# Causal sparsemax attention, residual layer normalisation and a top-two expert feed-forward layer

A Trainium2 kernel in raw Bass, and a series of changes to it. Each change is traced through the code, then its result is given.

`schedule` builds one list of items over eight batches, and in each pass s it interleaves scores for batch s + 1, attention for batch s, routing for batch s - 1, the experts of batch s - 2 and the projection of batch s + 2. Each engine's block walks that same list through `each` and runs its own part of every item, so waits on semaphores are what order the engines. Scores go through three rotating PSUM banks guarded by `s_ready` and `s_free`; the Vector engine keeps the eight largest of each strided chunk in `top`, and `thresholds` sorts them into the sparsemax threshold `tau`, with flagged rows repaired afterwards. Layer normalisation is split between Vector, Pool and Scalar, and the expert pipeline rotates three `hid` buffers counted by `hid_ready` and `down_done`. The estimates in `Order` decide only where items fall in the list.

## The inputs

The reference program's inputs, by name, type and shape:

~~~text
L0_attn_x: float32 [8, 512, 128]
L0_attn_w_attn: float32 [128, 384]
L0_attn_b_attn: float32 [384]
L0_attn_w_proj: float32 [128, 128]
L0_attn_b_proj: float32 [128]
L0_ffn_router_w: float32 [128, 8]
L0_ffn_expert_bias: float32 [8]
L0_ffn_w1: float32 [8, 128, 128]
L0_ffn_w2: float32 [8, 128, 128]
L0_ffn_w3: float32 [8, 128, 128]
L0_ffn_sw1: float32 [128, 128]
L0_ffn_sw2: float32 [128, 128]
L0_ffn_sw3: float32 [128, 128]
~~~

## The kernel

This version passes the check below. Parts that the changes do not touch are left out, as marked.

~~~python
import concourse.bass as bass
from concourse import mybir
from contextlib import ExitStack
F32 = mybir.dt.float32
BF16 = mybir.dt.bfloat16
I32 = mybir.dt.int32
ALU = mybir.AluOpType
ACT = mybir.ActivationFunctionType
AX = mybir.AxisListType.X
B, T, C = 8, 512, 128
H = 16
HD = C // H
P = 128
QT = T // P
NT = B * QT
NE = 8
PARTS = 3
KROWS = PARTS * PARTS * HD
KTAU = KROWS + PARTS
ROWSETS = H * QT
CH = 4
TOP = 8
NJ = NE + 1
HALF = T // 2
TILES = 2 * NJ
LAG = 2
SLACK = -0.1
EARLY = 3
TAU_LATENCY = 8
TRANSPOSED_WAIT = 0.5
RELU = 0.6
BEHIND = 2
NORM = 2
SORT = 13
ROUTE = 19
MASKED = -1e30
EPS = 1e-5
SBANKS = 3
NEWTON = 24
FEW = 3
CLOSE = 3e-6
JOBS = 40
SCALE = 1.0 / float(HD) ** 0.5
class Batch:
    def __init__(self, n):
        self.n, self.pair, self.p = n, n // 2, n % 2
BATCHES = [Batch(n) for n in range(B)]
def tiles_of_transposed(g):
    for j in range(4):
        yield 0, [(j, 0)]
    for j in range(4):
        yield 1, [(j, 1), (j, 3)]
    for j in (0, 2):
        yield 2, [(j, 2), (j + 1, 2)]
class Order:
    PE = dict(up=0.85, down=0.43, transposed=0.22, turn_out=0.9, turn_x1=0.9, logits=1.7, project_x=0.9,
              project_qk=0.85, project_v=1.7, project_y=1.7, turn_gates=0.2, count_short=0.1, turn_tau=0.2)
    DVE = dict(sort=22.5, residual=2.2, sum_out=2.2, flags=1.2, route=0.1, fix=1.3)
    SCORES_PE, SCORES_DVE = 0.054, 0.13
    SCORES_PE0, SCORES_DVE0 = 0.054, 0.27
    TIMES_V = (0.92, 0.92, 0.43)
    EXPERT_POOL = 1.48
    def __init__(self):
        self.items = []
        self.pe = self.dve = self.pool = self.act = 0.0
        self.relu = [0.0, 0.0]
        self.banks = [0.0] * SBANKS
        self.hidden = []
        self.batch, self.row = None, 0
        self.before_sort = ()
    def add(self, kind, b, *args):
        if b is None:
            return
        self.items.append((kind, b) + args)
        if kind == "scores":
            keys = args[0] % QT + 1
            self.pe = max(self.pe, self.banks[0]) + self.SCORES_PE * keys + self.SCORES_PE0
            self.dve = max(self.dve, self.pe) + self.SCORES_DVE * keys + self.SCORES_DVE0
            self.banks = self.banks[1:] + [self.dve]
            return
        if kind == "up":
            self.pool = max(self.pool, self.pe + 1.4) + self.EXPERT_POOL
            self.hidden.append(self.pool)
        elif kind == "down":
            self.pe = max(self.pe, self.hidden.pop(0))
        elif kind == "transposed":
            self.pe = max(self.pe, self.relu[0])
            self.act = max(self.act, self.pe + TRANSPOSED_WAIT) + RELU
            self.relu = [self.relu[1], self.act]
        elif kind == "times_v":
            self.pe += self.TIMES_V[args[1]]
        self.pe += self.PE.get(kind, 0.0)
        self.dve += self.DVE.get(kind, 0.0)
    def scores_of(self, b):
        self.batch, self.row = b, 0
    def scores(self, n=1):
        for _ in range(n):
            if self.batch and self.row < ROWSETS:
                self.add("scores", self.batch, self.row)
                self.row += 1
                if self.row == ROWSETS:
                    for _ in self.before_sort:
                        pass
                    self.add("sort", self.batch)
    def fill(self):
        ready = max(self.pe, self.relu[0]) + SLACK
        while self.batch and self.row < ROWSETS and self.banks[0] <= ready:
            self.scores()
            ready = max(self.pe, self.relu[0]) + SLACK
def schedule():
    def known(n):
        return BATCHES[n] if 0 <= n < B else None
    order = Order()
    add = order.add
    def project(b):
        yield add("project_x", b)
        yield add("project_qk", b, 0)
        yield add("project_qk", b, 1)
        yield add("project_v", b)
        add("second_parts", b)
        yield add("store_parts", b)
    def choose(b):
        yield add("turn_x1", b)
        yield None
        yield add("logits", b)
        yield None
        yield add("route", b, 0)
        add("route", b, 1)
        yield add("softmax", b)
        yield None
        for step in range(2, ROUTE):
            yield add("route", b, step)
        yield add("turn_gates", b)
    def experts(b):
        for j in range(TILES + LAG):
            if j < TILES:
                add("up", b, j)
            if j >= LAG:
                add("down", b, j - LAG)
            yield
    def attention(b):
        waiting = []
        n = 0
        for g in range(4):
            for block, parts in tiles_of_transposed(g):
                add("transposed", b, n, g, block, parts)
                n += 1
                if waiting and n - waiting[0][1] > BEHIND:
                    add("times_v", b, *waiting.pop(0)[0])
                if n % 10 in (4, 8, 0):
# ... lines 151 to 155 left out
    for _ in project(BATCHES[0]):
        pass
    add("load_stacks", BATCHES[0])
    for s in range(-1, B + 2):
        c, b, f, o, p = known(s + 1), known(s), known(s - 1), known(s - 2), known(s + 2)
        order.scores_of(c)
        if s != B:
            expert = experts(o)
        if o and s < B:
            while order.pe < order.dve - EARLY and next(expert, True) is None:
                pass
        add("count_short", b)
        order.pe = max(order.pe, order.dve)
        add("residual", f)
        add("flags", b)
        next(expert, None)
        add("fix", b)
        order.pe = max(order.pe, order.dve)
        add("turn_tau", b)
        tau_sent = order.pe + TAU_LATENCY
        for _ in expert:
            order.fill()
        add("scale_x1", f)
        add("pad_v", b)
        add("load_residual", b)
        add("bias_residual", b)
        while b and c and order.pe < tau_sent and order.row < ROWSETS:
            order.scores()
        order.fill()
        add("copy_out", o)
        chosen, projected = choose(f), project(p)
        order.before_sort = chosen
        if s == B - 1:
            add("turn_out", o)
            add("sum_out", o)
            expert = experts(f)
            for n, _ in enumerate(attention(b)):
                if n == 30:
                    add("scale_out", o)
                next(chosen, None)
                if next(chosen, True):
                    next(expert, None)
        else:
            for n, _ in enumerate(attention(b)):
                order.fill()
                if n == 1:
                    add("turn_out", o)
                elif n == 3:
                    add("sum_out", o)
                elif n == 12:
                    add("scale_out", o)
                if n > 6 and n % 5 == 0:
                    next(projected, None)
                if n > 3:
                    next(chosen, None)
        for _ in projected:
            pass
        for _ in chosen:
            pass
        order.scores(ROWSETS)
        add("copy_y", b)
        add("project_y", b)
        add("load_stacks", p)
    return order.items
def program(nc, x, w_attn, b_attn, w_proj, b_proj, router_w, expert_bias, w1, w2, w3, sw1, sw2, sw3, out):
    q_parts = nc.dram_tensor("q_parts", (B, PARTS, C, T), BF16).ap()
    k_parts = nc.dram_tensor("k_parts", (B, PARTS, C, T), BF16).ap()
    gates_dram = nc.dram_tensor("gates_t", (NT * NE, P), F32).ap()
    ctx = ExitStack()
    with ctx:
        def sb(name, shape, dt=F32):
            return ctx.enter_context(nc.sbuf_tensor(name, shape, dt))
        def ps(name):
            return ctx.enter_context(nc.psum_tensor(name, [P, T], F32))
        def sem(name):
            return ctx.enter_context(nc.semaphore(name))
# ... lines 232 to 239 left out
        minus_half = sb("minus_half", [P, QT])
        order = sb("order", [P, NE])
        w_sb = sb("w_sb", [P, 3 * C])
        bias_qk = sb("bias_qk", [P, 2])
# ... lines 244 to 383 left out
        CONSTS = 13
        LATER_LOADS = 11
        def each(eng, parts_of):
            for kind, b, *args in items:
                if kind in parts_of:
                    parts_of[kind](b, *args)
        def banks_of_experts(b):
            if b.n >= B - 2:
                return s_ps[0], s_ps[1], s_ps[2]
            return work, t_ps[0], t_ps[1]
        def flagged_tiles(eng, body):
            listed = eng.value_load(plan_i[0:1, 0:1], min_val=0, max_val=TOP)
            with eng.If(listed):
                with eng.Fori(0, listed) as i:
                    body(eng.value_load(list_i[0:1, bass.ds(i, 1)], min_val=0, max_val=ROWSETS - 1))
                more = eng.value_load(plan_i[0:1, 1:2], min_val=0, max_val=1)
                with eng.If(more):
                    with eng.Fori(0, ROWSETS) as r:
                        flag = eng.value_load(short_i[0:1, bass.ds(r, 1)], min_val=0, max_val=1)
                        with eng.If(flag):
                            body(r)
        def take_turn(eng, sem):
            eng.wait_ge(sem, 1)
            eng.sem_clear(sem)
        @block.sync
        def _(sp):
            def load_x(b):
                sp.dma_start(x_in[:], x[b.n].rearrange("(t p) c -> p t c", p=P)).then_inc(x_loaded, 16)
# ... lines 412 to 423 left out
            def project_x(b):
                if b.n + 1 < B:
                    sp.wait_ge(pre_ready, 4 * b.n + 1)
                    load_x(BATCHES[b.n + 1])
# ... lines 428 to 451 left out
            def turn_tau(b):
                sp.wait_ge(tau_pool, 2 * b.n + 2)
                for i in range(PARTS):
                    sp.dma_start(q_st[b.p][KROWS + i:KROWS + i + 1, :].rearrange("a (r t) -> a r t", t=P),
                                 tau_parts[:, i, :]).then_inc(tau_rows, 16)
            def load_residual(b):
                sp.wait_ge(residual_read, b.n)
                sp.dma_start(x_res[:], x[b.n].rearrange("(t p) c -> p t c", p=P)).then_inc(res_loaded, 16)
            def turn_gates(b):
                sp.wait_ge(gates_copied, b.n + 1)
                rows = QT * NE
                sp.dma_start(gates_dram[b.n * rows:(b.n + 1) * rows, :], g_t[:]).then_inc(gates_stored, 16)
                sp.wait_ge(gates_stored, 16 * b.n + 16)
                sp.wait_ge(hid_ready, TILES * b.n)
                for i in range(2):
                    size = rows // 2 * P
                    src = bass.AP(gates_dram.tensor, (2 * b.n + i) * size, [[0, P], [1, size]])
                    sp.dma_start(gate[i][:].rearrange("p t e n -> p (t e n)"), src).then_inc(gate_loaded[i], 16)
            def scale_out(b):
                sp.wait_ge(result_ready, b.n + 1)
                sp.dma_start(out[b.n].rearrange("(t p) c -> p t c", p=P), f_summed[:]).then_inc(sent, 16)
            each(sp, dict(project_x=project_x, store_parts=store_parts, load_stacks=load_stacks,
                          turn_tau=turn_tau, load_residual=load_residual, turn_gates=turn_gates,
# ... lines 475 to 477 left out
        def _(pool):
            nc.gpsimd.memset(ident[:], 0.0).then_inc(consts, 1)
            pool.wait_ge(consts, 1)
            nc.gpsimd.affine_select(out=ident[:], in_=ident[:], compare_op=ALU.not_equal, fill=1.0,
                                    base=0, pattern=[[-1, P]], channel_multiplier=1).then_inc(consts, 1)
            nc.gpsimd.memset(mask_q[:], 0.0).then_inc(consts, 1)
            nc.gpsimd.memset(restart[:], 1.0).then_inc(consts, 1)
            pool.wait_ge(consts, 4)
            nc.gpsimd.affine_select(out=mask_q[:], in_=mask_q[:], compare_op=ALU.is_ge, fill=MASKED,
                                    base=T - P, pattern=[[-1, 2 * T - P]],
# ... lines 488 to 501 left out
            def project_qk(b, j):
                pool.wait_ge(pre_act, 8 * b.n + 3 + 2 * j)
                nc.gpsimd.tensor_tensor(rest[j][:], rest[j][:], parts[j][:, 0, :], ALU.subtract
                                        ).then_inc(pre_pool, 1)
            def second_parts(b):
                for j in range(2):
                    pool.wait_ge(pre_act, 8 * b.n + 7 + j)
                    nc.gpsimd.tensor_tensor(parts[j][:, 2, :], rest[j][:], parts[j][:, 1, :], ALU.subtract
                                            ).then_inc(pre_pool, 1)
            def turn_tau(b):
                pool.wait_ge(tau_act, 3 * b.n + 2)
                nc.gpsimd.tensor_tensor(tau_rest[:], tau_t[:], tau_parts[:, 0, :], ALU.subtract).then_inc(tau_pool, 1)
                pool.wait_ge(tau_act, 3 * b.n + 3)
                nc.gpsimd.tensor_tensor(tau_parts[:, 2, :], tau_rest[:], tau_parts[:, 1, :],
                                        ALU.subtract).then_inc(tau_pool, 1)
            def pad_v(b):
                if b.n == 0:
                    pool.wait_ge(v_zeroed, 1)
                    pool.wait_ge(loaded, LATER_LOADS * 16)
                pool.wait_ge(av_done, 12 * b.n)
                pool.wait_ge(pre_act, 8 * b.n + 6)
                for r in range(4):
                    dst = v_pad[:].rearrange("p k (j r) c -> p k j r c", r=4)[:, :, :, r, HD * r:HD * r + HD]
# ... lines 525 to 529 left out
            def bias_residual(b):
                pool.wait_ge(res_loaded, 16 * b.n + 16)
                nc.gpsimd.tensor_tensor(x_res[:], x_res[:], bias_y[:].unsqueeze(1).broadcast_to([P, QT, C]),
                                        ALU.add).then_inc(res_biased, 1)
            def mask(b, g, blk):
                pool.wait_ge(p_ready, JOBS * b.n + 10 * g + (4, 8, 10)[blk])
                for kt in ((0,), (1, 3), (2,))[blk]:
                    at = T - P if kt == 3 else 0
                    on_diagonal = p_t[blk][:, :, at:at + P]
                    last = nc.gpsimd.affine_select(out=on_diagonal, in_=on_diagonal, compare_op=ALU.is_ge,
                                                   fill=0.0, base=0, pattern=[[0, 4], [1, P]],
                                                   channel_multiplier=-1)
                last.then_inc(p_masked, 1)
            def one_over_deviation(b, step, moments, shifted, minus_mean, var_shifted, rstd, ready):
                pool.wait_ge(step, NORM * b.n + NORM)
                nc.gpsimd.tensor_scalar(shifted[:], moments[:, :, 1], EPS, None, ALU.add).then_inc(var_shifted, 1)
                nc.gpsimd.tensor_scalar(minus_mean[:], moments[:, :, 0], -1.0, None, ALU.mult).then_inc(var_shifted, 1)
                pool.wait_ge(var_shifted, 3 * b.n + 2)
                nc.gpsimd.tensor_tensor(rstd[:], shifted[:], minus_half[:], ALU.pow).then_inc(var_shifted, 1)
                pool.wait_ge(var_shifted, 3 * b.n + 3)
                nc.gpsimd.tensor_tensor(minus_mean[:], minus_mean[:], rstd[:], ALU.mult).then_inc(ready, 1)
            def residual(b):
                one_over_deviation(b, norm_step, moments, shifted, minus_mean, var_shifted, rstd, rstd_ready)
            def sum_out(b):
                one_over_deviation(b, f_norm_step, f_moments, f_shifted, f_minus_mean, f_var_shifted, f_rstd,
                                   f_rstd_ready)
            def up(b, j):
                half, k, h = j // NJ, j % NJ, hid[j % (LAG + 1)]
                if b.n < B - 2:
                    pool.wait_ge(up_act, 2 * TILES * b.n + 2 * j + 2)
                    if b.n or j > LAG:
                        pool.wait_ge(down_done, TILES * b.n + j - LAG)
                    product = nc.gpsimd.tensor_tensor(h[:], silu[j % 2][:], lin[j % 2][:], ALU.mult)
                    product.then_inc(gate_step if k else hid_ready, 1)
                    if k:
                        pool.wait_ge(gate_step, 2 * NE * b.n + half * NE + k)
                else:
                    pool.wait_ge(product_ready, TILES * (b.n - (B - 2)) + j + 1)
                    if k == 0:
                        pool.wait_ge(hid_ready, TILES * b.n + j)
                        pool.sem_inc(hid_ready, 1)
                if k:
                    if k == 1:
                        pool.wait_ge(gate_loaded[half], 16 * b.n + 16)
                    h3 = h[:].rearrange("p (t n) -> p t n", n=P)
                    nc.gpsimd.tensor_tensor(h3, h3, gate[half][:, :, k - 1, :], ALU.mult).then_inc(hid_ready, 1)
            each(pool, dict(project_qk=project_qk, second_parts=second_parts, turn_tau=turn_tau,
                            pad_v=pad_v, bias_residual=bias_residual, mask=mask, residual=residual, sum_out=sum_out, up=up))
        @block.tensor
        def _(pe):
            pe.wait_ge(consts, 2)
            pe.wait_ge(first_loaded, 32)
            pe.sem_inc(s_free, SBANKS)
            pe.sem_inc(fix_done, 1)
            def project_x(b):
                pe.wait_ge(x_loaded, 16 * b.n + 16)
                if b.n:
                    pe.wait_ge(pre_act, 8 * b.n - 2)
                if b.n > 3:
                    pe.wait_ge(o_read, b.n - 3)
                for t in range(QT):
                    last = nc.tensor.transpose(work[:, t * P:(t + 1) * P], x_in[:, t, :], ident[:])
                last.then_inc(pre_ready, 1)
            def project_qk(b, j):
                pe.wait_ge(pre_act, 8 * b.n + 1 + 2 * j)
                nc.tensor.matmul(work[:], w_sb[:, j * C:(j + 1) * C], x_t[:], start=True, stop=True
                                 ).then_inc(pre_ready, 1)
            def project_v(b):
                pe.wait_ge(pre_act, 8 * b.n + 5)
                for t in range(QT):
                    last = nc.tensor.matmul(work[:, t * P:(t + 1) * P], x_t[:, t * P:(t + 1) * P],
                                            w_sb[:, 2 * C:3 * C], start=True, stop=True)
                last.then_inc(pre_ready, 1)
            def scores(b, r):
                p, h, qt = b.p, r // QT, r % QT
                if r == 0:
                    pe.wait_ge(stacks[p], 64 * b.pair + 64)
                    pe.wait_ge(consts, CONSTS)
                    pe.wait_ge(loaded, LATER_LOADS * 16)
                pe.wait_ge(s_free, ROWSETS * b.n + r + 1)
                bank = s_ps[(b.n * ROWSETS + r) % SBANKS]
                w = (qt + 1) * P
                nc.tensor.matmul(bank[:, 0:w], q_st[p][0:KROWS, h * T + qt * P:h * T + qt * P + P],
                                 k_st[p][0:KROWS, h * T:h * T + w], start=True, stop=False)
                nc.tensor.matmul(bank[:, w - P:w], ident16[:], mask_q[:, T - P:T], start=False, stop=True
                                 ).then_inc(s_ready, 1)
            def count_short(b):
                pe.wait_ge(tau_ready, b.n + 1)
                pe.wait_ge(residual_read, b.n)
                nc.tensor.matmul(misc[0:1, 0:ROWSETS], ones_col[:], short[:], start=True, stop=True
                                 ).then_inc(short_counted, 1)
            def fix(b):
                pe.wait_ge(flags_ready, b.n + 1)
                def scores_to_fix(r):
# ... lines 624 to 634 left out
            def turn_tau(b):
                pe.wait_ge(tau_final, b.n + 1)
                nc.tensor.transpose(misc[0:ROWSETS, 0:P], neg_tau[:], ident[:]).then_inc(tau_turned, 1)
# ... lines 638 to 665 left out
            def project_y(b):
                pe.wait_ge(y_copied, b.n + 1)
                pe.wait_ge(gates_copied, b.n)
                for t in range(QT):
                    last = nc.tensor.matmul(misc[:, t * P:(t + 1) * P], y_sb[:, t * P:(t + 1) * P], wp_sb[:],
                                            start=True, stop=True)
                last.then_inc(y_projected, 1)
            def turn_x1(b):
                pe.wait_ge(x1_ready, b.n + 1)
                if b.n + 1 < B:
                    pe.wait_ge(tau_act, 3 * (b.n + 1) + 2)
                for t in range(QT):
                    last = nc.tensor.transpose(misc[:, t * P:(t + 1) * P], x1[b.n % 3][:, t, :], ident[:])
                last.then_inc(x1_turned, 1)
            def logits(b):
                pe.wait_ge(x1_copied, b.n + 1)
                for t in range(QT):
                    last = nc.tensor.matmul(misc[:, t * NE:(t + 1) * NE], x1_t[:, t * P:(t + 1) * P], rw[:],
                                            start=True, stop=True)
                last.then_inc(logits_ready, 1)
            def turn_gates(b):
                pe.wait_ge(route_step, ROUTE * b.n + ROUTE)
                nc.tensor.transpose(misc[0:QT * NE, 0:P], gates[:].rearrange("p t e -> p (t e)"), ident[:]
                                    ).then_inc(gates_turned, 1)
            def up(b, j):
                half, k = j // NJ, j % NJ
                if j == 0 and b.n >= B - 2:
                    pe.wait_ge(s_free, ROWSETS * B + SBANKS)
                elif j == 0:
                    pe.wait_ge(o_read, b.n)
                    if b.n + 3 < B:
                        pe.wait_ge(pre_act, 8 * (b.n + 3) + 6)
                if j > 1:
                    pe.wait_ge(up_act, 2 * TILES * b.n + 2 * j - 2)
                bank = banks_of_experts(b)[j % 2]
                xs = x1_t[:, half * HALF:(half + 1) * HALF]
                nc.tensor.matmul(bank[:, 0:HALF], wu[:, k, :], xs, start=True, stop=True)
                nc.tensor.matmul(bank[:, HALF:T], wv[:, k, :], xs, start=True, stop=True).then_inc(up_ready, 1)
            def down(b, j):
                half, k = j // NJ, j % NJ
                pe.wait_ge(hid_ready, TILES * b.n + j + 1)
                if j == 0:
                    pe.wait_ge(o_copied, b.n)
                *_, o_ps = banks_of_experts(b)
                nc.tensor.matmul(o_ps[:, half * HALF:(half + 1) * HALF], wd[:, k, :], hid[j % (LAG + 1)][:],
                                 start=k == 0, stop=k == NJ - 1).then_inc(down_done, 1)
            def turn_out(b):
                pe.wait_ge(o_copied, b.n + 1)
                pe.wait_ge(o_read, b.n)
                for t in range(QT):
                    last = nc.tensor.transpose(work[:, t * P:(t + 1) * P], o_t[:, t * P:(t + 1) * P], ident[:])
                last.then_inc(o_turned, 1)
# ... lines 718 to 722 left out
        def _(act):
# ... lines 724 to 726 left out
            def project_x(b):
                act.wait_ge(pre_ready, 4 * b.n + 1)
                nc.scalar.copy(x_t[:], work[:]).then_inc(pre_act, 1)
            def project_qk(b, j):
                act.wait_ge(pre_ready, 4 * b.n + 2 + j)
                if j == 0:
                    act.wait_ge(stored, 96 * b.n)
                scale = SCALE if j == 0 else 1.0
                for dst in (rest[j][:], parts[j][:, 0, :]):
                    nc.scalar.activation(dst, work[:], ACT.Identity, bias=bias_qk[:, j:j + 1], scale=scale
                                         ).then_inc(pre_act, 1)
            def project_v(b):
                act.wait_ge(pre_ready, 4 * b.n + 4)
                if b.n > 2:
                    act.wait_ge(v_padded, b.n - 2)
                nc.scalar.copy(v_nat[b.n % 3][:].rearrange("p t c -> p (t c)"), work[:]).then_inc(pre_act, 1)
            def second_parts(b):
                for j in range(2):
                    act.wait_ge(pre_pool, 4 * b.n + j + 1)
                    nc.scalar.copy(parts[j][:, 1, :], rest[j][:]).then_inc(pre_act, 1)
            def turn_tau(b):
                act.wait_ge(tau_turned, b.n + 1)
                act.wait_ge(tau_pool, 2 * b.n)
                nc.scalar.copy(tau_t[:], misc[0:ROWSETS, 0:P]).then_inc(tau_act, 1)
                act.wait_ge(tau_rows, 48 * b.n)
                nc.scalar.copy(tau_parts[:, 0, :], misc[0:ROWSETS, 0:P]).then_inc(tau_act, 1)
                act.wait_ge(tau_pool, 2 * b.n + 1)
                nc.scalar.copy(tau_parts[:, 1, :], tau_rest[:]).then_inc(tau_act, 1)
            def transposed(b, n, g, blk, tiles):
                if b.n or g:
                    act.wait_ge(av_done, 12 * b.n + 3 * g + blk - 2)
                act.wait_ge(t_ready, JOBS * b.n + n + 1)
                j = tiles[0][0]
                if blk == 2:
                    dst, src = p_t[2][:, j:j + 2, :], t_ps[n % 2][:].rearrange("p (a n) -> p a n", a=2)
                else:
                    dst, src = p_t[blk][:, j, :], t_ps[n % 2][:]
                nc.scalar.activation(dst, src, ACT.Relu).then_inc(p_ready, 1)
            def copy_y(b):
                act.wait_ge(av_done, 12 * b.n + 12)
                act.wait_ge(y_projected, b.n)
                nc.scalar.copy(y_sb[:], y_ps[:]).then_inc(y_copied, 1)
            def turn_x1(b):
                act.wait_ge(x1_turned, b.n + 1)
                act.wait_ge(up_ready, TILES * b.n)
                nc.scalar.copy(x1_t[:], misc[:]).then_inc(x1_copied, 1)
            def softmax(b):
                act.wait_ge(route_step, ROUTE * b.n + 2)
                nc.scalar.activation(score[:], score[:], ACT.Exp).then_inc(exped, 1)
            def turn_gates(b):
                act.wait_ge(gates_turned, b.n + 1)
                act.wait_ge(gates_stored, 16 * b.n)
                nc.scalar.copy(g_t[:], misc[0:QT * NE, 0:P]).then_inc(gates_copied, 1)
            def up(b, j):
                act.wait_ge(up_ready, TILES * b.n + j + 1)
                if b.n or j > 1:
                    act.wait_ge(hid_ready, TILES * b.n + j - 1)
                bank = banks_of_experts(b)[j % 2]
                nc.scalar.activation(silu[j % 2][:], bank[:, 0:HALF], ACT.Silu).then_inc(up_act, 1)
                nc.scalar.copy(lin[j % 2][:], bank[:, HALF:T]).then_inc(up_act, 1)
            def normalise(dst, src, minus_mean, rstd, ready):
                for t in range(QT):
                    last = nc.scalar.activation(dst[:, t, :], src[:, t, :], ACT.Identity,
                                                bias=minus_mean[:, t:t + 1], scale=rstd[:, t:t + 1])
                last.then_inc(ready, 1)
            def scale_x1(b):
                act.wait_ge(rstd_ready, b.n + 1)
                if b.n > 2:
                    act.wait_ge(o_read, b.n - 2)
                normalise(x1[b.n % 3], summed, minus_mean, rstd, x1_ready)
            def scale_out(b):
                act.wait_ge(f_rstd_ready, b.n + 1)
                normalise(f_summed, f_summed, f_minus_mean, f_rstd, result_ready)
            def copy_out(b):
                *_, o_ps = banks_of_experts(b)
                act.wait_ge(down_done, TILES * b.n + TILES)
                act.wait_ge(o_turned, b.n)
                nc.scalar.copy(o_t[:], o_ps[:]).then_inc(o_copied, 1)
            each(act, dict(project_x=project_x, project_qk=project_qk, project_v=project_v,
                           second_parts=second_parts, turn_tau=turn_tau, transposed=transposed,
                           scale_x1=scale_x1, scale_out=scale_out, copy_y=copy_y, turn_x1=turn_x1, softmax=softmax, turn_gates=turn_gates, up=up,
                           copy_out=copy_out))
        @block.vector
        def _(dve):
            for i in range(2):
                nc.vector.memset(k_st[i][64:96, :], 1.0).then_inc(rows_of_ones, 1)
            nc.vector.memset(v_pad[:], 0.0).then_inc(v_zeroed, 1)
            nc.vector.memset(top[:, 0:ROWSETS:QT, CH - 1, :], MASKED)
            dve.wait_ge(consts, CONSTS)
            dve.wait_ge(loaded, LATER_LOADS * 16)
            def chain(sem, b, per):
                n = [0]
                def link(ins):
                    n[0] += 1
                    assert n[0] <= per
                    ins.then_inc(sem, 1)
                    dve.wait_ge(sem, per * b.n + n[0])
                return link
            def scores(b, r):
                dve.wait_ge(s_ready, ROWSETS * b.n + r + 1)
                w = (r % QT + 1) * P
                count = CH if r % QT else CH - 1
                for k in range(count):
                    last = nc.vector.max(top[:, r, k, :], s_ps[(b.n * ROWSETS + r) % SBANKS][:, k:w:count])
                last.then_inc(s_free, 1)
            def by_rows(ap):
                return ap.rearrange("p (r i) -> p r i", i=2 * TOP)
            def every_row(table):
                return table[:].unsqueeze(1).broadcast_to([P, ROWSETS, 2 * TOP])
            def thresholds(b):
                link = chain(sort_step, b, SORT)
                dve.wait_ge(s_free, ROWSETS * b.n + SBANKS + ROWSETS)
                def exchange(dst, src, size, stride, count):
                    s = src[:, 0:count].rearrange("p (g a s) -> p g a s", a=2, s=stride)
                    d = dst[:, 0:count].rearrange("p (g a s) -> p g a s", a=2, s=stride)
                    nc.vector.tensor_tensor(d[:, :, 0, :], s[:, :, 0, :], s[:, :, 1, :], ALU.max)
                    link(nc.vector.tensor_tensor(d[:, :, 1, :], s[:, :, 0, :], s[:, :, 1, :], ALU.min))
                pairs = top[:].rearrange("p r (m a) i -> p (r m) a i", a=2)
                merged = m_a[:].rearrange("p (g a i) -> p g a i", a=2, i=TOP)
                nc.vector.tensor_tensor(merged[:, :, 0, :], pairs[:, :, 0, :], pairs[:, :, 1, ::-1], ALU.max)
                link(nc.vector.tensor_tensor(merged[:, :, 1, :], pairs[:, :, 0, :], pairs[:, :, 1, ::-1], ALU.min))
                exchange(m_b, m_a, TOP, 4, ROWSETS * CH * TOP)
                exchange(m_a, m_b, TOP, 2, ROWSETS * CH * TOP)
                exchange(m_b, m_a, TOP, 1, ROWSETS * CH * TOP)
                two = m_b[:].rearrange("p (r m i) -> p r m i", m=2, i=2 * TOP)
                kept = ROWSETS * 2 * TOP
                link(nc.vector.tensor_tensor(m_a[:, 0:kept].rearrange("p (r i) -> p r i", i=2 * TOP),
                                             two[:, :, 0, :], two[:, :, 1, ::-1], ALU.max))
                exchange(m_b, m_a, 2 * TOP, 8, kept)
                exchange(m_a, m_b, 2 * TOP, 4, kept)
# ... lines 857 to 860 left out
                link(nc.vector.tensor_tensor_scan(prefix, restart[:].rearrange("p r i -> p (r i)"), ranked, 0.0,
                                                  ALU.mult, ALU.add))
                link(nc.vector.scalar_tensor_tensor(out=by_rows(prefix), in0=by_rows(prefix), scalar=1.0,
                                                    in1=every_row(recip_k), op0=ALU.subtract, op1=ALU.mult))
                nc.vector.tensor_reduce(tau[:], prefix.rearrange("p (r i) -> p r i", i=2 * TOP), AX, ALU.max)
                link(nc.vector.tensor_reduce(last_kept[:], top[:, :, :, TOP - 1], AX, ALU.max))
# ... lines 867 to 869 left out
                nc.vector.tensor_tensor(short[:], last_kept[:], tau[:], ALU.is_gt).then_inc(tau_ready, 1)
            def flags(b):
                link = chain(flag_step, b, 3)
                dve.wait_ge(short_counted, b.n + 1)
# ... lines 874 to 884 left out
            def newton_step():
# ... lines 886 to 893 left out
                nc.vector.scalar_tensor_tensor(out=fix_tau[:], in0=fix_sum[:, 0:1], scalar=fix_sum[:, 1:2],
                                               in1=fix_tau[:], op0=ALU.mult, op1=ALU.add)
                dve.drain()
            def fix(r):
                nc.vector.tensor_copy(fix_tau[:], tau[:, bass.ds(r, 1)])
                take_turn(dve, fix_scores)
# ... lines 900 to 911 left out
                nc.vector.tensor_copy(tau[:, bass.ds(r, 1)], fix_tau[:]).then_inc(fix_done, 1)
                dve.drain()
            def fix_thresholds(b):
                flagged_tiles(dve, fix)
                nc.vector.tensor_scalar(neg_tau[:], tau[:], -1.0, None, ALU.mult).then_inc(tau_final, 1)
            def normalise_moments(link, total, stats, moments):
                for t in range(QT):
                    last = nc.vector.bn_stats(stats[:, t, :], total[:, t, :])
                link(last)
                for t in range(QT):
                    last = nc.vector.bn_aggr(moments[:, t, :], stats[:, t, :])
                link(last)
            def residual(b):
                dve.wait_ge(y_projected, b.n + 1)
                dve.wait_ge(res_biased, b.n + 1)
                dve.wait_ge(x1_ready, b.n)
                nc.vector.tensor_tensor(summed[:], misc[:].rearrange("p (t c) -> p t c", c=C), x_res[:],
                                        ALU.add).then_inc(residual_read, 1)
                dve.wait_ge(residual_read, b.n + 1)
                normalise_moments(chain(norm_step, b, NORM), summed, stats, moments)
            logits_ps = misc[:, 0:QT * NE].rearrange("p (t e) -> p t e", e=NE)
            def over_experts(ap):
                return ap.unsqueeze(2).broadcast_to([P, QT, NE])
            def over_tiles(ap):
                return ap.unsqueeze(1).broadcast_to([P, QT, NE])
            def route(b, step):
                dve.wait_ge(route_step, ROUTE * b.n + step)
                if step == 0:
                    dve.wait_ge(logits_ready, b.n + 1)
                    ins = nc.vector.tensor_reduce(most[:], logits_ps, AX, ALU.max)
                elif step == 1:
                    ins = nc.vector.tensor_tensor(score[:], logits_ps, over_experts(most[:]), ALU.subtract)
                elif step == 2:
                    dve.wait_ge(exped, b.n + 1)
                    ins = nc.vector.tensor_reduce(most[:], score[:], AX, ALU.add)
                elif step == 3:
                    ins = nc.vector.reciprocal(most[:], most[:])
                elif step == 4:
                    ins = nc.vector.tensor_tensor(score[:], score[:], over_experts(most[:]), ALU.mult)
                elif step == 5:
                    ins = nc.vector.tensor_tensor(biased[:], score[:], over_tiles(bias_e[:]), ALU.add)
                elif step in (6, 12):
                    ins = nc.vector.tensor_reduce(most[:], biased[:], AX, ALU.max)
                elif step in (7, 13):
                    ins = nc.vector.tensor_tensor(equal[:], biased[:], over_experts(most[:]), ALU.is_equal)
                elif step in (8, 14):
                    ins = nc.vector.tensor_tensor(equal[:], equal[:], over_tiles(order[:]), ALU.mult)
                elif step in (9, 15):
                    ins = nc.vector.tensor_reduce(most[:], equal[:], AX, ALU.max)
                elif step in (10, 16):
                    ins = nc.vector.tensor_tensor(chosen[step // 16][:], equal[:], over_experts(most[:]),
                                                  ALU.is_equal)
                elif step == 11:
                    ins = nc.vector.scalar_tensor_tensor(out=biased[:], in0=chosen[0][:], scalar=MASKED,
                                                         in1=biased[:], op0=ALU.mult, op1=ALU.add)
                elif step == 17:
                    ins = nc.vector.tensor_tensor(gates[:], chosen[0][:], chosen[1][:], ALU.add)
                else:
                    ins = nc.vector.tensor_tensor(gates[:], gates[:], score[:], ALU.mult)
                ins.then_inc(route_step, 1)
            def sum_out(b):
                dve.wait_ge(o_turned, b.n + 1)
                dve.wait_ge(sent, 16 * b.n)
                nc.vector.tensor_tensor(f_summed[:], work[:].rearrange("p (t c) -> p t c", c=C), x1[b.n % 3][:],
                                        ALU.add).then_inc(o_read, 1)
                dve.wait_ge(o_read, b.n + 1)
                normalise_moments(chain(f_norm_step, b, NORM), f_summed, f_stats, f_moments)
            def up(b, j):
                if b.n >= B - 2:
                    dve.wait_ge(up_act, 2 * TILES * b.n + 2 * j + 2)
                    dve.wait_ge(down_done, TILES * b.n + j - LAG)
                    product = nc.vector.tensor_tensor(hid[j % (LAG + 1)][:], silu[j % 2][:], lin[j % 2][:], ALU.mult)
                    product.then_inc(product_ready, 1)
            each(dve, dict(scores=scores, sort=thresholds, flags=flags, fix=fix_thresholds, residual=residual,
                           route=route, sum_out=sum_out, up=up))
_INS = ["L0_attn_x", "L0_attn_w_attn", "L0_attn_b_attn", "L0_attn_w_proj", "L0_attn_b_proj",
        "L0_ffn_router_w", "L0_ffn_expert_bias", "L0_ffn_w1", "L0_ffn_w2", "L0_ffn_w3",
        "L0_ffn_sw1", "L0_ffn_sw2", "L0_ffn_sw3"]
def kernel(**inputs):
    import numpy as _np
    import concourse.bacc as _bacc
    from concourse import mybir as _mybir
    from concourse.bass_utils import run_bass_kernel_spmd as _run
    nc = _bacc.Bacc("TRN2", target_bir_lowering=False, num_devices=1)
    arrays, args = {}, []
    for name in _INS:
        a = _np.ascontiguousarray(inputs[name])
        arrays[f"in_{name}"] = a
        args.append(nc.dram_tensor(f"in_{name}", a.shape, _mybir.dt.from_np(a.dtype), kind="ExternalInput").ap())
    args.append(nc.dram_tensor("out_0", (B, T, C), _mybir.dt.float32, kind="ExternalOutput").ap())
# ... lines 1002 to 1005 left out
~~~

## The check

Each version is built for the chip and then run in the instruction-level simulator with its race detector on. The run must end, and the outputs must be finite and agree with the reference within bounds. A version can fail by a data race (a PSUM bank conflict among them), a semaphore race, a deadlock, NaN or inf, wrong values, a read of memory that it has not written, or a refusal by the build. The simulator fills memory that was never written with NaN and refuses most reads of bytes that still belong to an earlier tile.

## Change 1, to the kernel above

~~~diff
--- before.py
+++ after.py
@@ -811,7 +811,6 @@
             for i in range(2):
                 nc.vector.memset(k_st[i][64:96, :], 1.0).then_inc(rows_of_ones, 1)
             nc.vector.memset(v_pad[:], 0.0).then_inc(v_zeroed, 1)
-            nc.vector.memset(top[:, 0:ROWSETS:QT, CH - 1, :], MASKED)
             dve.wait_ge(consts, CONSTS)
             dve.wait_ge(loaded, LATER_LOADS * 16)
             def chain(sem, b, per):
@@ -825,9 +824,9 @@
             def scores(b, r):
                 dve.wait_ge(s_ready, ROWSETS * b.n + r + 1)
                 w = (r % QT + 1) * P
-                count = CH if r % QT else CH - 1
-                for k in range(count):
-                    last = nc.vector.max(top[:, r, k, :], s_ps[(b.n * ROWSETS + r) % SBANKS][:, k:w:count])
+                chunks = s_ps[(b.n * ROWSETS + r) % SBANKS][:, 0:w].rearrange("p (n c) -> p c n", c=CH)
+                for k in range(CH):
+                    last = nc.vector.max(top[:, r, k, :], chunks[:, k, :])
                 last.then_inc(s_free, 1)
             def by_rows(ap):
                 return ap.rearrange("p (r i) -> p r i", i=2 * TOP)
~~~

The change splits every score row into CH = 4 strided chunks, writes all four slots of `top` for every rowset, and drops the initial memset of slot CH - 1 to MASKED. Two things are to be checked: whether every slot of `top` that `thresholds` reads has been written in that batch, and whether the four views in `chunks` together cover all `w` columns exactly once.

`scores` is emitted for r from 0 to 63, and `for k in range(CH):` now issues four `nc.vector.max` per row into `top[:, r, k, :]`. That is 64 × 4 = 256 slots of eight values, the whole buffer, each with one writer per batch. The last of the four carries `.then_inc(s_free, 1)`, as it already did for rows with `r % QT` nonzero. `s_free` starts at SBANKS = 3, so `dve.wait_ge(s_free, ROWSETS * b.n + SBANKS + ROWSETS)` passes only after all 64 rows of the batch are counted. The reads of `top` in `thresholds` are closed by `link` waits on `sort_step`, so the next batch's rows overwrite `top` behind them. No slot depends on the deleted memset.

`w` takes the values 128, 256, 384 and 512, all multiples of CH = 4. In "p (n c) -> p c n" column 4n + k belongs to view k alone, for n below w / 4. The views hold 32, 64, 96 or 128 columns each, so every column is seen once and each view has at least eight candidates.

Verdict: it passes the check.

Result: the version passed the check.

## Change 2, to the kernel above

~~~diff
--- before.py
+++ after.py
@@ -55,7 +55,7 @@
 class Order:
     PE = dict(up=0.85, down=0.43, transposed=0.22, turn_out=0.9, turn_x1=0.9, logits=1.7, project_x=0.9,
               project_qk=0.85, project_v=1.7, project_y=1.7, turn_gates=0.2, count_short=0.1, turn_tau=0.2)
-    DVE = dict(sort=22.5, residual=2.2, sum_out=2.2, flags=1.2, route=0.1, fix=1.3)
+    DVE = dict(sort=22.5, residual=2.2, sum_out=2.2, scale_x1=1.1, scale_out=1.1, flags=1.2, route=0.1, fix=1.3)
     SCORES_PE, SCORES_DVE = 0.054, 0.13
     SCORES_PE0, SCORES_DVE0 = 0.054, 0.27
     TIMES_V = (0.92, 0.92, 0.43)
@@ -67,7 +67,6 @@
         self.banks = [0.0] * SBANKS
         self.hidden = []
         self.batch, self.row = None, 0
-        self.before_sort = ()
     def add(self, kind, b, *args):
         if b is None:
             return
@@ -99,8 +98,6 @@
                 self.add("scores", self.batch, self.row)
                 self.row += 1
                 if self.row == ROWSETS:
-                    for _ in self.before_sort:
-                        pass
                     self.add("sort", self.batch)
     def fill(self):
         ready = max(self.pe, self.relu[0]) + SLACK
@@ -184,7 +181,6 @@
         order.fill()
         add("copy_out", o)
         chosen, projected = choose(f), project(p)
-        order.before_sort = chosen
         if s == B - 1:
             add("turn_out", o)
             add("sum_out", o)
@@ -202,11 +198,11 @@
                     add("turn_out", o)
                 elif n == 3:
                     add("sum_out", o)
-                elif n == 12:
+                elif n == 6:
                     add("scale_out", o)
-                if n > 6 and n % 5 == 0:
+                elif n > 6 and n % 5 == 0:
                     next(projected, None)
-                if n > 3:
+                elif n > 3:
                     next(chosen, None)
         for _ in projected:
             pass
~~~

The change removes `before_sort`, adds `scale_x1` and `scale_out` to the DVE cost table, moves "scale_out" to n == 6, and makes the steps of `projected` and `chosen` exclusive branches. Two things are to be checked: whether `route` steps queued behind "sort" wait only on items emitted earlier, and whether `work` is read by `sum_out` before `project_x` of a later batch overwrites it.

`choose` emits "turn_x1", "logits", the `route` steps, "softmax" and "turn_gates" in dependency order. Each `route` step waits on `route_step` for its predecessor, step 0 also on `logits_ready` and step 2 on `exped`, all raised by items earlier in the list. The printed waits of `thresholds` are on `s_free`, raised by its own batch's `scores` rows, and on `sort_step`. Neither side waits on the other, so "sort" may fall between two `route` steps without closing a circle. `for _ in chosen:` finishes them before "project_y", whose `gates_copied` wait guards `misc`.

In one pass p.n = o.n + 4. "turn_out" at n == 1 fills `work`; "sum_out" at n == 3 reads it and raises `o_read` to o.n + 1. `projected` first advances at n == 10, and `pe.wait_ge(o_read, b.n - 3)` in `project_x` asks for p.n - 3 = o.n + 1, that very read. "scale_out" at n == 6 needs `f_rstd_ready` from Pool's part of "sum_out" and touches `f_summed`. The new estimates shift only `scores`, "sort" and early expert items, whose waits look to earlier passes or to earlier items of their own sequence.

Verdict: it passes the check.

Result: the version passed the check.

## Change 3, to the kernel above

~~~diff
--- before.py
+++ after.py
@@ -55,7 +55,7 @@
 class Order:
     PE = dict(up=0.85, down=0.43, transposed=0.22, turn_out=0.9, turn_x1=0.9, logits=1.7, project_x=0.9,
               project_qk=0.85, project_v=1.7, project_y=1.7, turn_gates=0.2, count_short=0.1, turn_tau=0.2)
-    DVE = dict(sort=22.5, residual=2.2, sum_out=2.2, flags=1.2, route=0.1, fix=1.3)
+    DVE = dict(sort=22.5, residual=2.2, sum_out=2.2, scale_x1=1.1, scale_out=1.1, flags=1.2, route=0.1, fix=1.3)
     SCORES_PE, SCORES_DVE = 0.054, 0.13
     SCORES_PE0, SCORES_DVE0 = 0.054, 0.27
     TIMES_V = (0.92, 0.92, 0.43)
@@ -67,7 +67,6 @@
         self.banks = [0.0] * SBANKS
         self.hidden = []
         self.batch, self.row = None, 0
-        self.before_sort = ()
     def add(self, kind, b, *args):
         if b is None:
             return
~~~

The change adds `scale_x1` and `scale_out` to the DVE cost table and deletes the initial `self.before_sort = ()`, while `scores` still iterates over that attribute. Two things are to be checked: whether `schedule` assigns `order.before_sort` before any call of `scores` reaches ROWSETS, and whether the item order under the new cost estimates keeps every wait behind the item that satisfies it.

`before_sort` is read only when `self.row == ROWSETS`, that is at row 64. Ahead of the loop, `project` brings `order.pe` to 0.9 + 0.85 + 0.85 + 1.7 = 4.3. At s = -1 the batches b, f and o are None, so only `fill` places rows ahead of `order.before_sort = chosen`. Three rows bring `pe` to 4.786 and `banks[0]` to 4.808, while `ready` is 4.686, so the loop stops. The remaining `fill` calls change neither number, and the `tau_sent` loop needs b. `order.before_sort = chosen` is therefore reached at row 3. In later passes the attribute holds at least the previous, exhausted generator.

The new estimates raise `order.dve`, which moves `scores`, "sort" and early expert items. A `scores` row needs stacks from the previous pass's "load_stacks" and the row three before it. Experts of o wait on `pre_act`, `o_copied` and `gate_loaded`, all from items in earlier passes or earlier in their own sequence. A drained `chosen` starts with `turn_x1`, whose `x1_ready` and `tau_act` come from "scale_x1" and "turn_tau", emitted before the assignment. Every wait still looks backwards.

Verdict: it passes the check.

Result: the version passed the check.

## Change 4, on top of change 2

~~~diff
--- before.py
+++ after.py
@@ -55,7 +55,7 @@
 class Order:
     PE = dict(up=0.85, down=0.43, transposed=0.22, turn_out=0.9, turn_x1=0.9, logits=1.7, project_x=0.9,
               project_qk=0.85, project_v=1.7, project_y=1.7, turn_gates=0.2, count_short=0.1, turn_tau=0.2)
-    DVE = dict(sort=22.5, residual=2.2, sum_out=2.2, scale_x1=1.1, scale_out=1.1, flags=1.2, route=0.1, fix=1.3)
+    DVE = dict(sort=22.5, residual=2.2, sum_out=2.2, flags=1.2, route=0.1, fix=1.3)
     SCORES_PE, SCORES_DVE = 0.054, 0.13
     SCORES_PE0, SCORES_DVE0 = 0.054, 0.27
     TIMES_V = (0.92, 0.92, 0.43)
@@ -562,7 +562,6 @@
                 else:
                     pool.wait_ge(product_ready, TILES * (b.n - (B - 2)) + j + 1)
                     if k == 0:
-                        pool.wait_ge(hid_ready, TILES * b.n + j)
                         pool.sem_inc(hid_ready, 1)
                 if k:
                     if k == 1:
~~~

The change takes `scale_x1` and `scale_out` out of the DVE cost table and removes the Pool wait on `hid_ready` ahead of `pool.sem_inc(hid_ready, 1)` in `up`. Two things are to be checked: whether `hid_ready` reaches each count only once the matching `hid` tile is complete, and whether the order built from the new estimates keeps each wait behind its producer.

Batches 6 and 7 take Pool's else branch, and with TILES = 18 batch 6 starts `hid_ready` at 108. For j = 8 the gate multiply into `hid[2]` raises it from 116 to 117 on completion, and `down` of j = 8 waits for 108 + 8 + 1 = 117. For j = 9, k is 0, and Pool runs `pool.sem_inc(hid_ready, 1)` once `product_ready` reaches 10.

That product waits for `down_done` at 115, and Scalar's `up` of j = 9 waits for `hid_ready` at 116. PE issues `up` of j = 9 before `down` of j = 8, so nothing here requires 117. The Trainium skill's page "PSUM — Partial Sum Buffer" says semaphore operations run on the sequencer, which waits for earlier instructions to be dispatched, not completed. The `sem_inc` can take 116 to 117 while the multiply is running, and `down` then reads an unfinished `hid[2]`. The wait for 117 can be met by either update.

The second place is not what decides: the removed estimates only shift where `scores`, "sort" and early expert items stand, still behind their producers.

Verdict: it fails with a semaphore race.

Result: the version failed with a semaphore race.

~~~text
SemaphoreRace: Pool (I-1364) increments semaphore 157:hid_ready from 117 to 118 and is not ordered after PE (I-6444)'s wait for it >= 117, which can be met by Pool (I-1362) (incremented it to 117) and also by this update: on hardware the wait may pass after either.
~~~

## Change 5, to the kernel above

~~~diff
--- before.py
+++ after.py
@@ -924,11 +924,17 @@
             def residual(b):
                 dve.wait_ge(y_projected, b.n + 1)
                 dve.wait_ge(res_biased, b.n + 1)
-                dve.wait_ge(x1_ready, b.n)
                 nc.vector.tensor_tensor(summed[:], misc[:].rearrange("p (t c) -> p t c", c=C), x_res[:],
                                         ALU.add).then_inc(residual_read, 1)
                 dve.wait_ge(residual_read, b.n + 1)
                 normalise_moments(chain(norm_step, b, NORM), summed, stats, moments)
+            def scale_x1(b):
+                dve.wait_ge(rstd_ready, b.n + 1)
+                for t in range(QT):
+                    last = nc.vector.tensor_scalar(x1[b.n % 3][:, t, :], summed[:, t, :],
+                                                   moments[:, t, 0:1], rstd[:, t:t + 1], ALU.subtract, ALU.mult)
+                last.then_inc(x1_ready, 1)
+                dve.wait_ge(x1_ready, b.n + 1)
             logits_ps = misc[:, 0:QT * NE].rearrange("p (t e) -> p t e", e=NE)
             def over_experts(ap):
                 return ap.unsqueeze(2).broadcast_to([P, QT, NE])
@@ -976,14 +982,16 @@
                                         ALU.add).then_inc(o_read, 1)
                 dve.wait_ge(o_read, b.n + 1)
                 normalise_moments(chain(f_norm_step, b, NORM), f_summed, f_stats, f_moments)
-            def up(b, j):
-                if b.n >= B - 2:
-                    dve.wait_ge(up_act, 2 * TILES * b.n + 2 * j + 2)
-                    dve.wait_ge(down_done, TILES * b.n + j - LAG)
-                    product = nc.vector.tensor_tensor(hid[j % (LAG + 1)][:], silu[j % 2][:], lin[j % 2][:], ALU.mult)
-                    product.then_inc(product_ready, 1)
+            def scale_out(b):
+                dve.wait_ge(f_rstd_ready, b.n + 1)
+                for t in range(QT):
+                    last = nc.vector.tensor_scalar(f_summed[:, t, :], f_summed[:, t, :], f_moments[:, t, 0:1],
+                                                   f_rstd[:, t:t + 1], ALU.subtract, ALU.mult)
+                last.then_inc(result_ready, 1)
+                dve.wait_ge(result_ready, b.n + 1)
             each(dve, dict(scores=scores, sort=thresholds, flags=flags, fix=fix_thresholds, residual=residual,
-                           route=route, sum_out=sum_out, up=up))
+                           scale_x1=scale_x1, route=route, sum_out=sum_out,
+                           scale_out=scale_out))
 _INS = ["L0_attn_x", "L0_attn_w_attn", "L0_attn_b_attn", "L0_attn_w_proj", "L0_attn_b_proj",
         "L0_ffn_router_w", "L0_ffn_expert_bias", "L0_ffn_w1", "L0_ffn_w2", "L0_ffn_w3",
         "L0_ffn_sw1", "L0_ffn_sw2", "L0_ffn_sw3"]
~~~

The change adds `scale_x1` and `scale_out` to the Vector engine, removes its `up`, and drops the `x1_ready` wait in `residual`; the Scalar engine's block is untouched. Two things are to be checked: whether each write and increment for `x1`, `f_summed`, `x1_ready` and `result_ready` happens once per batch, and whether the Pool wait on `product_ready` has an instruction that satisfies it.

`each(act, ...)` still lists `scale_x1` and `scale_out`, and the Vector dictionary now lists both names too, so one item in the list runs on two engines. For batch 0, Scalar waits for `rstd_ready` to reach 1 and writes `x1[0][:, 0, :]`; Vector waits for the same count and writes the same bytes with `tensor_scalar`. `rstd_ready` comes from Pool after `norm_step` reaches 2, so Scalar is ordered behind Vector's `bn_aggr` but not behind Vector's `scale_x1`. The closing `dve.wait_ge(x1_ready, b.n + 1)` holds back Vector alone. The two writes of `x1[0]` have no order between them. `x1_ready` and `result_ready` also gain two per batch, and `f_summed` would be normalised twice in place.

Pool's `up` waits on `product_ready` from batch 6 onward, and the diff deletes `product.then_inc(product_ready, 1)`, the increment paired with that wait. This second fault would stop Pool, but the experts of batch 6 start at s = 7. "scale_x1" of batch 0 stands at s = 1, so the race on `x1[0]` is met first.

Verdict: it fails with a data race.

Result: the version failed with a data race.

~~~text
RaceCondition: Single-core race (core 0)
WRITE(x1_0) without proper synchronization with prior op WRITE(x1_0) which is DVE instruction #588, but this WRITE is only synchronized with DVE instructions through #576.
Prior Instruction I-9752 : DVE TensorScalarPtr wait:S[rstd_ready]>=1 out=[dt.float32@x1_0_set:[[512, 128], [1, 128]]] in=[dt.float32@summed_set:[[512, 128], [1, 128]], dt.float32@moments_set:[[8, 128], [1, 1]], dt.float32@rstd_set:[[4, 128], [1, 1]]] op0=AluOpType.subtract reverse0=False op1=AluOpType.mult reverse1=False apply_transpose=False is_tensor_scalar_addr=False is_scalar_tensor_tensor=False is_tensor_tensor_scan=False negate_second_output=False 
[cut]
~~~

## Change 6, on top of change 2

~~~diff
--- before.py
+++ after.py
@@ -55,7 +55,7 @@
 class Order:
     PE = dict(up=0.85, down=0.43, transposed=0.22, turn_out=0.9, turn_x1=0.9, logits=1.7, project_x=0.9,
               project_qk=0.85, project_v=1.7, project_y=1.7, turn_gates=0.2, count_short=0.1, turn_tau=0.2)
-    DVE = dict(sort=22.5, residual=2.2, sum_out=2.2, scale_x1=1.1, scale_out=1.1, flags=1.2, route=0.1, fix=1.3)
+    DVE = dict(sort=22.5, residual=2.2, sum_out=2.2, flags=1.2, route=0.1, fix=1.3)
     SCORES_PE, SCORES_DVE = 0.054, 0.13
     SCORES_PE0, SCORES_DVE0 = 0.054, 0.27
     TIMES_V = (0.92, 0.92, 0.43)
@@ -807,7 +807,6 @@
             for i in range(2):
                 nc.vector.memset(k_st[i][64:96, :], 1.0).then_inc(rows_of_ones, 1)
             nc.vector.memset(v_pad[:], 0.0).then_inc(v_zeroed, 1)
-            nc.vector.memset(top[:, 0:ROWSETS:QT, CH - 1, :], MASKED)
             dve.wait_ge(consts, CONSTS)
             dve.wait_ge(loaded, LATER_LOADS * 16)
             def chain(sem, b, per):
~~~

The change takes `scale_x1` and `scale_out` out of the DVE cost table and removes the memset that sets slot CH - 1 of `top` to MASKED for every QT-th rowset. Two things are to be checked: whether every slot of `top` that `thresholds` reads is written beforehand, and whether the order built from the new estimates keeps each wait behind its producer.

`count = CH if r % QT else CH - 1` gives three for r = 0, 4, ..., 60, so in those 16 rowsets `nc.vector.max` fills slots 0 to 2 of `top` and never slot 3. The deleted line wrote exactly `top[:, 0:ROWSETS:QT, CH - 1, :]`, 16 × 8 = 128 values per partition.

In `thresholds`, `pairs` groups slots as 0 with 1 and 2 with 3, and the first `tensor_tensor` into `merged[:, :, 0, :]` takes `pairs[:, :, 1, ::-1]`, that is slots 1 and 3 of every rowset. The wait before it, for `s_free` at 67 in batch 0, counts finished rows and not slots. The first sort of the run therefore reads slot 3 of rowset 0, which nothing has filled. On a chip, leftover bytes would enter the merge and the `last_kept` maximum.

At the second place, the lower estimates shift `scores` rows and early expert items, yet "sort" is appended only when `self.row == ROWSETS`, behind all 64 rows. The order is intact, but no position of the items supplies the missing write of `top`.

Verdict: it reads memory that it has not written, or goes out of bounds.

Result: the version read memory that it had not written, or went out of bounds.

~~~text
RuntimeError: Attempt to read data for sbuf tensor top (id: 43) accessed memory that's partially uninitialized
~~~

## Change 7, on top of change 2

~~~diff
--- before.py
+++ after.py
@@ -55,7 +55,7 @@
 class Order:
     PE = dict(up=0.85, down=0.43, transposed=0.22, turn_out=0.9, turn_x1=0.9, logits=1.7, project_x=0.9,
               project_qk=0.85, project_v=1.7, project_y=1.7, turn_gates=0.2, count_short=0.1, turn_tau=0.2)
-    DVE = dict(sort=22.5, residual=2.2, sum_out=2.2, scale_x1=1.1, scale_out=1.1, flags=1.2, route=0.1, fix=1.3)
+    DVE = dict(sort=22.5, residual=2.2, sum_out=2.2, flags=1.2, route=0.1, fix=1.3)
     SCORES_PE, SCORES_DVE = 0.054, 0.13
     SCORES_PE0, SCORES_DVE0 = 0.054, 0.27
     TIMES_V = (0.92, 0.92, 0.43)
~~~

The change takes the `scale_x1` and `scale_out` entries out of the DVE cost table, so that these items no longer advance `order.dve` in the schedule. Two things are to be checked: whether the rows that `fill` now places keep every wait on `s_ready` and `s_free` behind its producer, and whether `chosen` may fall on either side of "sort" without breaking a dependency.

Number the rows R = 64 * b.n + r. PE's `scores` waits for `s_free` to reach R + 1. The semaphore starts at SBANKS = 3 and gains one per row that Vector finishes, so the wait needs row R - 3, the previous user of bank R % 3 and an earlier item. Vector's `s_ready` wait for R + 1 is met by the second matmul of the same item, which PE issues in the same row order. At r = 0 the `stacks` wait looks to "load_stacks", added one pass before, or ahead of the loop for batch 0. `fill` may therefore place any number of rows at any of its calls. The early expert items shift too, but their waits look to earlier passes or to earlier items of their own sequence.

"sort" follows row 63 and waits on `s_free` at 64 * b.n + 67, raised by Vector's own rows. `route` waits on `route_step`, `logits_ready` and `exped`, and every item raising these stands earlier in `choose` or in the previous batch's `choose`. Neither waits on the other, so a `route` step runs on either side. `for _ in chosen:` still completes "turn_gates" before `project_y` waits for `gates_copied` and overwrites `misc`.

Verdict: it passes the check.

Result: the version passed the check.
